# A change to a kernel

A Trainium2 kernel in raw Bass. Each change is traced through the code before it is run; then its result is given, and at the end why.

## The inputs

From the reference program:

~~~python
kernel_name = 'mk_seq_preln_d1_jaxref_r4_9b5737'
~~~

The reference program's inputs, by name, type and shape:

~~~text
L0_attn_x: float32 [8, 1024, 256]
L0_attn_mem: float32 [64, 256]
L0_attn_wq: float32 [256, 256]
L0_attn_wk: float32 [256, 256]
L0_attn_wv: float32 [256, 256]
L0_attn_wo: float32 [256, 256]
L0_attn_w1: float32 [1024, 256]
L0_attn_b1: float32 [1024]
L0_attn_w2: float32 [256, 1024]
L0_attn_b2: float32 [256]
L0_attn_lin1: float32 [256, 256]
L0_attn_lin2: float32 [256, 256]
L0_attn_alpha: float32 []
L0_attn_theta: float32 []
L0_ffn_gate_w: float32 [8, 256]
L0_ffn_gate_b: float32 [8]
L0_ffn_W1: float32 [8, 256, 1024]
L0_ffn_b1: float32 [8, 1024]
L0_ffn_W2: float32 [8, 1024, 256]
L0_ffn_b2: float32 [8, 256]
~~~

## The kernel

This version passes the check below. Parts that the changes do not touch are left out, as marked.

~~~python
import numpy as np
import concourse.bass as bass
from concourse import mybir
from concourse.alu_op_type import AluOpType as ALU
from contextlib import ExitStack
F32 = mybir.dt.float32
F32R = mybir.dt.float32r
BF16 = mybir.dt.bfloat16
I32 = mybir.dt.int32
U16 = mybir.dt.uint16
ACTF = mybir.ActivationFunctionType
AX = mybir.AxisListType
P = 128
B, S, D = 8, 1024, 256
# ... lines 15 to 157 left out
def attention_phase(nc, io, sems, shared, next_xT, next_b1, oT_out):
    with ExitStack() as ctx:
# ... lines 160 to 664 left out
                    rest_x(*u[1:])
            for a in TURNS:
                early, late = steps_at(a)
                for kind, *key in early + late:
                    if kind == "x":
                        rest_x(*key)
                if a - 1 in turns:
                    normalise(a - 1)
                if 0 <= a and a % GRP == 0 and a // GRP + 3 < NGRP:
                    root(a // GRP + 3)
                if a - 3 in turns and a - 3 < last:
                    halve_av(a - 3)
                if a - 1 in w1_turns:
                    rest_w1(w1_turns.index(a - 1))
        def sync(e):
            sp = Engine(e)
            def load_x(G):
                sp.wait_ge(*xn_made.at(G - 2))
                e.dma_start(x_g[G % 2][:], x_v[G]).then_inc(*x_in[G % 2](G))
            def store_xn(G):
                n = min(2, blocks(G))
                if G == MEM:
                    sp.wait_ge(*mem_in.at(0))
                else:
                    sp.wait_ge(*xn_made.at(G))
                for h in range((blocks(G) + 1) // 2):
                    e.dma_start(io["xn_d"][2 * G + h][:, 0:n, :], xn[slot(G)][:, 2 * h:2 * h + n, :]).then_inc(*xn_out[slot(G)](G, h))
            def store_xT(G, h):
                s, n = slot(G), min(2, blocks(G))
                cols = slice(2 * h * P, (2 * h + n) * P)
                sp.wait_ge(*xT_full.at(G, h))
                e.dma_start(io["xT_d"][2 * G + h][:, :, 0:n * P], xT[s][:, :, cols]).then_inc(*xT_out[s](G, h))
            def store_out(G):
                n = min(2, blocks(G))
                sp.wait_ge(*out_full.at(G, KC - 1))
                for h in range((blocks(G) + 1) // 2):
                    e.dma_start(io["oT_d"][2 * G + h][:, :, 0:n * P], oT[:, :, 2 * h * P:(2 * h + n) * P]).then_inc(*oT_out(G, h))
            load_x(0)
            e.dma_start(ident[:], io["ident"]).then_inc(*ident_in(0))
            e.dma_start(xn[slot(MEM)][:, 0, :], io["memp"]).then_inc(*mem_in(0))
            for n, k in enumerate(names):
                e.dma_start(staged[n], io[k + "T"].rearrange("(c p) n -> p c n", p=P)).then_inc(*w_in[k](0))
            load_x(1)
            e.dma_start(masks[:], io["masks"].rearrange("m p k -> p m k")).then_inc(*masks_in(0))
            store_xn(MEM)
            store_xn(0)
            load_x(2)
            for u in opening():
                if u[0] == "apply":
                    store_xn(u[1])
                    load_x(u[1] + 2)
                elif u[0] == "x":
                    store_xT(*u[1:])
            for a in TURNS:
                G, j = a // GRP + 3, a % GRP
                early, late = steps_at(a)
                for kind, *key in early + late:
                    if kind == "x":
                        store_xT(*key)
                if 0 <= a and G < NGRP and j == 2:
                    store_xn(G)
                if 0 <= a and G + 2 < NGRP and j == 3:
                    load_x(G + 2)
                for _, G, m in output_at(a):
                    if m == KC - 1 and G != NGRP - 1:
                        store_out(G)
                if a == NBLK - 4 * GRP + 3:
                    sp.wait_ge(*xn_made.at(NGRP - 2))
                    e.dma_start(shared.x[0][:], w1_v[:, 0]).then_inc(*w1_in[0](0))
                if a == NBLK - 3 * GRP + 1:
                    sp.wait_ge(*xn_made.at(NGRP - 1))
                    e.dma_start(shared.x[1][:], w1_v[:, 1]).then_inc(*w1_in[1](0))
                if a == NBLK - GRP:
                    for k, G in enumerate((NGRP - 2, NGRP - 1)):
                        sp.wait_ge(*xn_out[k].at(G, 1))
                        sp.wait_ge(*tx_done.at(G, 1))
                        e.dma_start(xn[k][:], w2T_v[:, 4 * k:4 * k + 4]).then_inc(*w2T_in[k](0))
                    sp.wait_ge(*xT_out[0].at(NGRP - 2, 1))
                    sp.wait_ge(*xT_low.at(NGRP - 2, 1))
                    e.dma_start(shared.pair_xT(0), io["xT_d"][0]).then_inc(*next_xT(0))
# ... lines 745 to 751 stand in the diff
            block.gpsimd(gpsimd)
            block.sync(sync)
        sems.give_back(made)
class Routed:
    def __init__(self, sb, sems):
        self.rows = [sb(f"xn2_{i}", [P, GRP, 2 * ROW], U16) for i in range(3)]
        self.slot = [sb(f"scatter_rows{i}", [P, TOPK, GRP], I32) for i in range(2)]
        self.ident = sb("r_ident", [P, P])
        self.w2 = sb("r_w2_h", [P, HC, D], F32R), sb("r_w2_l", [P, HC, D], F32R)
        self.out = [[Signal(sems, f"rows_out{k}{i}", [(C, j) for C in range(i, NCH, 3) for j in range(SIZES[C])], 16, new=True)
                     for i in range(3)] for k in range(TOPK)]
    def tails(self, C):
        return self.rows[C % 3][:, :, 2 * D:].bitcast(F32)
    def landed(self, k, C):
        return self.out[k][C % 3].at(C, SIZES[C] - 1) if C >= 0 else (self.out[k][0].sem, 0)
    def scatter(self, e, io, k, C):
        for j in range(SIZES[C]):
            e.indirect_dma_start(
                io["xbuf_d"][k], bass.IndirectOffsetOnAxis(ap=self.slot[C % 2][:, k, j:j + 1], axis=0), self.rows[C % 3][:, j], None,
                bounds_check=NSLOT - 1, oob_is_err=False).then_inc(*self.out[k][C % 3](C, j))
def blocks_of(p):
    return 2 if p < NPAIR else 1
PAIRS = NPAIR + 1
TILES = 2 * NPAIR + 1
ZBANKS = 4
def by_dma(g):
    return 4 <= g < 2 * NPAIR
def gradient_banks():
    z = [("z", g, i) for g in range(TILES) for i in range(2)]
    out = [("hT", g, i) for g in range(2) for i in range(2)] + [("pred", 0), ("dT", 0)]
    for p in range(1, PAIRS):
        g = 2 * p
        out += [("dT", p - 1)] if p >= 2 else []
        out += [("dh", g - 2 + b, i) for b in range(2) for i in range(2)]
        out += [("g2", p - 1, 0)]
        out += [("hT", g, i) for i in range(2) if not by_dma(g)]
        out += [("g2", p - 1, 1)]
        out += [("hT", g + 1, i) for i in range(2) if p < NPAIR and not by_dma(g + 1)]
        out += [("g2", p - 1, t) for t in (2, 3)]
        g1 = [("g1", p - 1, t) for t in range(4)]
        out += g1 + [("pred", p)] if p < NPAIR else [("pred", p)] + g1[:2] + [("dT", p)] + g1[2:]
    out += [("dh", TILES - 1, i) for i in range(2)] + [(k, NPAIR, t) for k in ("g2", "g1") for t in range(4)]
    out.append(("sums",))
    return z, out
def chunk_blocks(C):
    return slice(sum(SIZES[:C]), sum(SIZES[:C + 1]))
def chunk_pairs(C):
    return [(h, chunk_blocks(C).start // 2 + h) for h in range(SIZES[C] // 2)]
def final_pair(C):
    return SIZES[C] // 2 - 1
def parts_of(C):
    return [slice(0, 2), slice(2, 4)] if C == NCH - 1 else [slice(0, GRP)]
def final_part(C):
    return C, len(parts_of(C)) - 1
def columns(blocks):
    return slice(blocks.start * P, blocks.stop * P)
def load_chunk(e, io, shared, chunk_in, C):
    xT = shared.xT[C % 2][:].rearrange("p (k t) -> p k t", k=KC)
    for h, pair in chunk_pairs(C):
        e.dma_start(xT[:, :, 2 * h * P:(2 * h + 2) * P], io["xT_d"][pair]).then_inc(*chunk_in[C % 2](C, h))
def gradient_phase(nc, io, sems, shared, halves, g1, g2, b1n, b2n, first_xT, b1_in, oT_out, chunk_in):
    with ExitStack() as ctx:
        made = []
        def sb(name, shape, dt=F32):
            return ctx.enter_context(nc.sbuf_tensor(name, shape, dt))
        def ps(name, shape, dt=F32):
            return ctx.enter_context(nc.psum_tensor(name, shape, dt))
        def signal(name, events, step=1):
            made.append(Signal(sems, name, events, step))
            return made[-1]
        hf = [sb(f"h_full{i}", [P, HID]) for i in range(2)]
        rest = [sb("silu_rest", [P, HID]), shared.oT]
        sp = shared.x + [sb(f"silu_slope{i}", [P, HID]) for i in (2, 3)]
        w1h, w1l = shared.w1
        w2Th, w2Tl = shared.w2T()
        firsth, firstl = shared.first_halves()
        w2h, w2l = sb("w2_h", [P, KC, HID], F32R), sb("w2_l", [P, KC, HID], F32R)
        w1_v = io["w1T"].rearrange("(c p) n -> p c n", p=P)
        w2T_v = io["w2T"].rearrange("(c p) n -> p c n", p=P)
        w2_v = io["w2"].rearrange("(c p) n -> p c n", p=P)
# ... lines 832 to 859 left out
        block = [slice(0, P), slice(P, 2 * P)]
# ... lines 861 to 920 left out
        def tensor(e):
            pe = Engine(e)
            def forward(p, b):
                g = 2 * p + b
                h, l = (firsth, firstl) if g == 0 else (xTh[:, :, block[b]], xTl[:, :, block[b]])
# ... lines 926 to 954 left out
            def transpose_d(p):
# ... lines 956 to 958 left out
                for b in range(blocks_of(p)):
                    for m in range(KC):
                        i = e.transpose(acc[:, (2 * b + m) * P:(2 * b + m + 1) * P], dpf[:, m, block[b]], ident[:])
                i.then_inc(*dT_done(p))
            def backward(p, b):
                g = 2 * p + b
                for half, hc in enumerate(cols):
# ... lines 966 to 968 left out
                    matmul_split(e, bank("dh", g, half)[:], [(dTh[:, k, block[b]], dTl[:, k, block[b]]) for k in range(KC)],
# ... lines 970 to 1046 left out
        def scalar(e):
# ... lines 1048 to 1091 left out
            def join_words(g):
# ... lines 1093 to 1098 left out
                for half, hc in enumerate(cols):
                    ks = slice(4 * half, 4 * half + 4)
                    e.activation(hTh[:, ks, block[b]], hT_f[b][:, hc].rearrange("p (k t) -> p k t", k=4), ACTF.Copy).then_inc(*moved_high[b](g, half))
            def round_hT(p, b):
                g = 2 * p + b
                for half in range(2):
# ... lines 1105 to 1107 left out
                    e.activation(hTh[:, 4 * half:4 * half + 4, block[b]], src, ACTF.Copy).then_inc(*hT_high(g, half))
# ... lines 1109 to 1206 left out
        def vector(e):
# ... lines 1208 to 1238 left out
            def rest_hT(p, b):
                g = 2 * p + b
                for half in range(2):
# ... lines 1242 to 1244 left out
                    e.tensor_tensor(hTl[:, ks, block[b]], src, hTh[:, ks, block[b]], ALU.subtract).then_inc(*hT_low(g, half))
# ... lines 1246 to 1405 left out
        def gpsimd(e):
# ... lines 1407 to 1414 left out
            def rest_moved(g):
                b = g % 2
                for half, hc in enumerate(cols):
                    ks = slice(4 * half, 4 * half + 4)
                    pool.wait_ge(*moved_high[b].at(g, half))
                    e.tensor_tensor(hTl[:, ks, block[b]], hT_f[b][:, hc].rearrange("p (k t) -> p k t", k=4),
                                    hTh[:, ks, block[b]], ALU.subtract).then_inc(*moved_low[b](g, half))
# ... lines 1422 to 1446 left out
                slope(g)
                if p < NPAIR:
                    slope(g + 1)
                rest_dz(g - 2)
                rest_dz(g - 1)
                for b in range(blocks_of(p)):
                    if by_dma(g + b):
                        rest_moved(g + b)
                if by_dma(g + 1):
                    pool.wait_ge(*h_low_v.at(g + 1))
                sum_dz(g - 2)
                if p == NPAIR:
                    rest_h(g)
            sum_dz(TILES - 2)
            pool.wait_ge(*final_dz_low.at(1))
            sum_dz(TILES - 1)
            pool.wait_ge(*chunk_high.at(0))
            e.tensor_tensor(halves[1][:, 0:KC * T], shared.xT[0][:], halves[0][:, 0:KC * T], ALU.subtract)
        def sync(e):
            sp_ = Engine(e)
            def load_xT(p):
                n, s = blocks_of(p), p % 2
                sp_.wait_ge(*xT_low.at(p - 2))
                e.dma_start(xT_f[s][:, :, 0:n * P], io["xT_d"][p][:, :, 0:n * P]).then_inc(*xT_in[s](p))
            def load_xn(p):
                n, s = blocks_of(p), p % 2
                sp_.wait_ge(*xn_low.at(p - 2))
                e.dma_start(xn_f[s][:, 0:n], io["xn_d"][p][:, 0:n]).then_inc(*xn_in[s](p))
            def move_words(g):
                b = g % 2
                sp_.wait_ge(*words_made[b].at(g))
                sp_.wait_ge(*words_joined[b].at(g - 2))
                e.dma_start(wordsT[b][:], hT_f[b][:].bitcast(U16), transpose=True).then_inc(*words_moved[b](g))
            def load_oT(p):
                n, s = blocks_of(p), p % 2
                sp_.wait_ge(*dp_made.at(p - 2))
                sp_.wait_ge(*(oT_out.at(p // 2, p % 2) if p < NPAIR else oT_out.at(MEM, 0)))
                e.dma_start(oT_f[s][:, :, 0:n * P], io["oT_d"][p][:, :, 0:n * P]).then_inc(*oT_in[s](p))
            e.dma_start(ident[:], io["ident"]).then_inc(*ident_in(0))
            e.dma_start(row_scale[:], io["mem_scale"]).then_inc(*scale_in(0))
            e.dma_start(b2c[:], io["b2c"]).then_inc(*b2_in(0))
            load_xT(1)
            for h in range(2):
                e.dma_start(io["oT_d"][2 * (NGRP - 1) + h],
                            shared.oT[:].rearrange("p (k t) -> p k t", k=KC)[:, :, 2 * h * P:(2 * h + 2) * P]).then_inc(*oT_out(NGRP - 1, h))
            for k in range(2):
                e.dma_start(sp[2 + k][:], w2_v[:, k]).then_inc(*w2_in[k](0))
            for p in range(2):
                load_xn(p)
                load_oT(p)
            xbuf_rows = [x.rearrange("(p a) d -> p (a d)", p=P) for x in io["xbuf_d"]]
            width, parts_n = 2 * CLEAR * ROW, NSLOT // P // CLEAR
            sp_.wait_ge(*zeroed.at("g1"))
            sp_.wait_ge(*oT_in[1].at(1))
            for n in range(SLOTS // P // CLEAR):
                e.dma_start(xbuf_rows[n // parts_n][:, n % parts_n * width:(n % parts_n + 1) * width],
                            g1[:].rearrange("p a b -> p (a b)").bitcast(U16)[:, 0:width]).then_inc(*rows_out(n))
            e.dma_start(rates[:, 0:2], io["rates"]).then_inc(*rates_in(0))
            e.dma_start(b1c[:], io["b1c"]).then_inc(*b1c_in(0))
            load_xT(2)
            load_xn(2)
            for p in range(1, NPAIR):
                for g in (2 * p, 2 * p + 1):
                    if by_dma(g):
                        move_words(g)
                if p + 2 < PAIRS:
                    load_xT(p + 2)
                load_oT(p + 1)
                if p + 2 < PAIRS:
                    load_xn(p + 2)
            sp_.wait_ge(*dz_summed.at(TILES - 4))
            e.dma_start(old_sb[0], old[0][1]).then_inc(*old_in[0](0))
            sp_.wait_ge(*slope_made.at(TILES - 2))
            e.dma_start(old_sb[1], old[1][1]).then_inc(*old_in[1](0))
            sp_.wait_ge(*h_taken(TILES - 2))
            sp_.wait_ge(*h_rest(TILES - 2))
            e.dma_start(old_sb[2], old[2][1]).then_inc(*old_in[2](0))
            sp_.wait_ge(*xT_low.at(NPAIR))
            load_chunk(e, io, shared, chunk_in, 0)
            sp_.wait_ge(*slope_made.at(TILES - 1))
# ... lines 1527 to 1533 stand in the diff
            block_.gpsimd(gpsimd)
            block_.sync(sync)
        sems.give_back(made)
def merge_banks():
    out = []
    for C in range(NCH):
        out += [("gate2", C - 1, m) for m in range(KC) if C]
        out += [("gate1", C, m) for m in range(KC)] + [("om", C, m) for m in range(KC)]
    return out + [("gate2", NCH - 1, m) for m in range(KC)]
def merge_phase(nc, io, sems, shared, routed, halves, g1, g2, b1n, b2n, chunk_in, first_w1, first_w2):
    with ExitStack() as ctx:
        made = []
        def sb(name, shape, dt=F32):
            return ctx.enter_context(nc.sbuf_tensor(name, shape, dt))
        def ps(name, shape, dt=F32):
            return ctx.enter_context(nc.psum_tensor(name, shape, dt))
        def signal(name, events, step=1, new=False):
            made.append(Signal(sems, name, events, step, new))
            return made[-1]
        w1h, w1l = shared.w1
        w2h, w2l = routed.w2
        lin_f = [sb(f"lin_f{i}", [P, KC, D]) for i in range(2)]
        lin = [[t[:, n * KC * D:(n + 1) * KC * D].rearrange("p (k d) -> p k d", k=KC) for t in shared.keys] for n in range(2)]
        gate, gate_b = sb("gate_w", [P, KC, E]), sb("gate_bias", [P, E])
        ident, before_f = routed.ident, sb("m_before_f", [P, P])
        earlier, ones = sb("m_before", [P, P], BF16), sb("m_ones", [P, P], BF16)
        experts = sb("expert_ids", [P, E])
        neg_half = sb("m_neg_half", [P, GRP])
        counts = sb("expert_counts", [P, TOPK, E])
        xT_f = [t[:].rearrange("p (k t) -> p k t", k=KC) for t in shared.xT]
        oT = [sb(f"m_oT{i}", [P, KC, T]) for i in range(2)]
        x_t = [t[:].rearrange("p (k t) -> p k t", k=KC) for t in shared.x]
        (xTh, oTh), (xTl, oTl) = ([t[:, i * KC * T:(i + 1) * KC * T].rearrange("p (k t) -> p k t", k=KC)
                                   for i in range(2)] for t in halves)
        sig = [sb(f"m_sig{i}", [P, T]) for i in range(NZ)]
        hf = [sb(f"m_hf{i}", [P, T]) for i in range(NZ)]
        hh, hl = sb("m_hh", [P, HC, T], F32R), sb("m_hl", [P, HC, T], F32R)
        om = sb("memT", [P, KC, T])
        omh, oml = (t[:, 2 * KC * D:2 * KC * D + KC * T].rearrange("p (k t) -> p k t", k=KC) for t in shared.keys)
        ga, gb = sb("gate1", [P, KC, T]), sb("gate2", [P, KC, T])
        x1 = [sb("x1_0", [P, GRP, D]), shared.oT[:].rearrange("p (j d) -> p j d", j=GRP)]
        rows = routed.rows
        x2 = sb("xn2_full", [P, GRP, D])
        gate_c, ones_f = sb("gate_centred", [P, KC, E]), sb("m_ones_f", [P, P])
        stats, mv, rstd = sb("m_stats", [P, GRP, 6]), sb("m_mv", [P, GRP, 2]), sb("m_rstd", [P, 2, GRP])
        lg, below, pr = sb("logits", [P, GRP, E]), sb("logits_below", [P, GRP, E + TOPK]), sb("router_probs", [P, GRP, E + TOPK])
        sm = sb("router_sum", [P, 2, GRP])
        top, top_p = sb("router_top", [P, GRP, 8]), sb("router_top_p", [P, GRP, TOPK])
        spare = sb("m_spare", [P, 1])
        idx = sb("router_idx", [P, GRP, 8], mybir.dt.uint32)
        idf = sb("router_idf", [P, TOPK, GRP])
        hot = sb("router_hot", [P, GRP + 1, TOPK, E], BF16)
        pos_e, pos = sb("router_pos_e", [P, TOPK, GRP, E]), sb("router_pos", [P, TOPK, GRP])
        keep = sb("router_keep", [P, TOPK, GRP])
        slots, slots2 = sb("router_slot", [P, TOPK, GRP]), sb("router_slot2", [P, TOPK, GRP])
        sidx = routed.slot
        tokens = sb("token_numbers", [P, NBLK])
        ps_z = [ps(f"m_ps_z{i}", [P, T]) for i in range(NZ)]
        ps_o = [ps(f"m_ps_o{i}", [P, T]) for i in range(2)]
        ps_r = ps("m_ps_r", [P, GRP, D])
        ps_s = ps("m_ps_s", [P, 512])
        ps_l, ps_c = ps_s[:, 0:GRP * E], ps_s[:, GRP * E:]
        x1_v = io["out"].rearrange("(b p) d -> p b d", p=P)
        use = merge_banks()
        turn = {u: n for n, u in enumerate(use)}
        kinds = {k: [u[1:] for u in use if u[0] == k] for k in ("gate1", "gate2", "om")}
        chunks = range(NCH)
        hidden_of = [(C, t) for C in chunks for t in range(HC)]
        own = [range(i, NCH, 2) for i in range(2)]
        n_hot = TOPK * E
        tails = [(C, n) for C in chunks for n in range(len(parts_of(C)))]
        gate_in, gate_b_in, ident_in, before_in, experts_in, tokens_in = (
            signal(f"m_{n}_in", [0], 16) for n in ("gate", "gate_b", "ident", "before", "experts", "tokens"))
        lin_in = [signal(f"lin_in{n}", [0], 16) for n in range(2)]
        oT_in = [signal(f"m_oT_in{i}", [(C, h) for C in own[i] for h, _ in chunk_pairs(C)], 16) for i in range(2)]
        x_in, x1_out = ([signal(f"m_{n}{i}", own[i], 16) for i in range(2)] for n in ("x_in", "x1_out"))
        z_done = signal("m_z_done", hidden_of)
        gate1_done, gate2_done, om_done = (signal(f"m_{k}_done", kinds[k]) for k in ("gate1", "gate2", "om"))
        merged_T, logits_done = (signal(n, tails) for n in ("merged_T", "logits_done"))
        gate_summed = signal("gate_summed", [0])
# ... lines 1614 to 2135 left out
            router(NCH - 1)
            choose_experts(NCH - 1)
            shift(NCH - 1)
            norm_apply(NCH - 1, 1)
            weigh(NCH - 1)
            dispatch(NCH - 1)
            dve.wait_ge(*e_w1_high.at(KC - 1))
            e.tensor_tensor(w1l[:, :, 0:HID // 2], g1[:, :, 0:HID // 2], w1h[:, :, 0:HID // 2], ALU.subtract)
        def gpsimd(e):
            pool = Engine(e)
            def rest_hidden(C, t):
                pool.wait_ge(*h_high.at(C, t))
                N = SIZES[C] * P
                e.tensor_tensor(hl[:, t, 0:N], hf[(HC * C + t) % NZ][:, 0:N], hh[:, t, 0:N], ALU.subtract).then_inc(*h_low(C, t))
            def root(C, n):
                blocks = parts_of(C)[n]
                pool.wait_ge(*var_made.at(C, n))
                pool.wait_ge(*const_set.at(1))
                e.tensor_tensor(rstd[:, 1, blocks], rstd[:, 0, blocks], neg_half[:, blocks], ALU.pow).then_inc(*rstd_made(C, n))
            def scatter(C, k):
                pool.wait_ge(*placed.at(C, 7))
                pool.wait_ge(*numbered.at(*final_part(C)))
                pool.wait_ge(*x2_split.at(*final_part(C)))
                routed.scatter(e, io, k, C)
            e.memset(ones[:], 1.0).then_inc(*const_set(0))
            e.memset(neg_half[:], -0.5).then_inc(*const_set(1))
            e.memset(counts[:], 0.0).then_inc(*const_set(2))
            for C in range(3):
                i = e.memset(routed.tails(C), 0.0)
            i.then_inc(*const_set(3))
            e.memset(ones_f[:], 1.0).then_inc(*const_set(4))
            e.memset(hot[:, GRP], 0.0).then_inc(*const_set(5))
            for C in chunks:
                for t in range(HC - 1):
                    rest_hidden(C, t)
                if C >= 1:
                    root(C - 1, 0)
                if C >= 2:
                    for k in range(TOPK):
                        scatter(C - 2, k)
            scatter(NCH - 2, 0)
            for n in range(2):
                root(NCH - 1, n)
            scatter(NCH - 1, 0)
        def sync(e):
            sp = Engine(e)
            def load_oT(C):
                sp.wait_ge(*merged.at(*final_part(C - 2)))
                for h, pair in chunk_pairs(C):
                    e.dma_start(oT[C % 2][:, :, 2 * h * P:(2 * h + 2) * P], io["oT_d"][pair]).then_inc(*oT_in[C % 2](C, h))
            def load_x(C):
                sp.wait_ge(*x_added.at(C - 2))
                e.dma_start(x_t[C % 2], io["xT"][C]).then_inc(*x_in[C % 2](C))
            def store_x1(C):
                sp.wait_ge(*x1_made.at(*final_part(C)))
                e.dma_start(x1_v[:, chunk_blocks(C)], x1[C % 2][:, 0:SIZES[C]]).then_inc(*x1_out[C % 2](C))
            load_oT(0)
            load_x(0)
            e.dma_start(gate[:], io["gateT"].rearrange("(c p) n -> p c n", p=P)).then_inc(*gate_in(0))
            e.dma_start(gate_b[:], io["gate_b"]).then_inc(*gate_b_in(0))
            e.dma_start(ident[:], io["ident"]).then_inc(*ident_in(0))
            e.dma_start(before_f[:], io["before"]).then_inc(*before_in(0))
            e.dma_start(experts[:], io["experts"]).then_inc(*experts_in(0))
            e.dma_start(tokens[:], io["tokens"]).then_inc(*tokens_in(0))
            for n, k in enumerate(("lin1", "lin2")):
                e.dma_start(lin_f[n][:], io[k + "T"].rearrange("(c p) n -> p c n", p=P)).then_inc(*lin_in[n](0))
            for C in chunks:
                if C + 1 < NCH:
                    load_oT(C + 1)
                if C >= 1:
                    store_x1(C - 1)
                if C + 1 < NCH:
                    load_x(C + 1)
                if C == 0:
                    e.dma_start(g1[:], io["W1"][0].rearrange("(c p) n -> p c n", p=P)).then_inc(*first_w1(0))
                    sp.wait_ge(*w2_low.at(1))
                    e.dma_start(g2[:], io["W2"][0].rearrange("(c p) n -> p c n", p=P)).then_inc(*first_w2(0))
                if C + 2 < NCH:
                    sp.wait_ge(*xT_low.at(C))
                    load_chunk(e, io, shared, chunk_in, C + 2)
# ... lines 2216 to 2222 stand in the diff
            block.gpsimd(gpsimd)
            block.sync(sync)
        sems.give_back(made)
ROUNDS = TOPK * E
def expert_phase(nc, io, sems, shared, routed, s1, s2, w1_in, w2_in):
    with ExitStack() as ctx:
        made = []
        def sb(name, shape, dt=F32):
            return ctx.enter_context(nc.sbuf_tensor(name, shape, dt))
        def ps(name, shape, dt=F32):
            return ctx.enter_context(nc.psum_tensor(name, shape, dt))
        def signal(name, events, step=1, new=False):
            made.append(Signal(sems, name, events, step, new))
            return made[-1]
        ident, b1 = routed.ident, sb("e_b1", [P, E, HC])
        b2 = sb("e_b2", [P, E, D])
        w1h, w1l = shared.w1
        w2h, w2l = routed.w2
        tail = [sb(f"slot_tail{i}", [P, SB, ROW - D]) for i in range(2)]
        words = [sb(f"slot_words{i}", [P, 2 * KC, CAP], U16) for i in range(2)]
        xf = sb("slotsT_full", [P, KC, CAP])
        first_words = words[0][:].rearrange("p a t -> p (a t)").rearrange("p (b n) -> p b n", b=SB)
        first_rows = xf[:].rearrange("p k t -> p (k t)").rearrange("p (b d) -> p b d", b=SB)
        xh, xl = sb("slotsT_h", [P, KC, CAP], F32R), sb("slotsT_l", [P, KC, CAP], F32R)
        hf = [sb(f"e_hf{i}", [P, CAP]) for i in range(NHF)]
        hh, hl = sb("e_hh", [P, HC, CAP], F32R), sb("e_hl", [P, HC, CAP], F32R)
        ys = sb("e_ys", [P, SB, D])
        rows = sb("token_rows", [P, SB, D])
        empty = sb("slot_empty", [P, SB])
        token = [sb(f"slot_token{i}", [P, SB], I32) for i in range(2)]
        prob = [sb(f"slot_prob{i}", [P, SB]) for i in range(2)]
        ps_z = [ps(f"e_ps_z{i}", [P, 2, 512]) for i in range(2)]
        ps_x = ps("e_ps_x", [P, 4 * D])
        ps_y = [ps(f"e_ps_y{i}", [P, 512]) for i in range(2)]
        x_v = [x.rearrange("(i b p) d -> i p b d", b=SB, p=P) for x in io["xbuf_d"]]
        first, others = ([0, 1], [2, 3], [4]), ([0, 1, 2, 3], [4])
        groups = [others if i else first for i in range(ROUNDS)]
        rounds = range(ROUNDS)
        ups = [(i, t) for i in rounds for t in range(HC)]
        halves_of = [(i, k) for i in rounds for k in range(2)]
        groups_of = [(i, n) for i in rounds for n in range(len(groups[i]))]
        rows_of = [(i, b) for i in rounds for b in range(SB)]
        b1_in, b2_in = (signal(f"e_{n}_in", [0], 16) for n in ("b1", "b2"))
        slots_in = [signal(f"slots_in{i}", [(r, b) for r in range(i or 2, ROUNDS, 2) for b in range(SB)], 16) for i in range(2)]
        first_in = [signal(f"first_slots_in{b}", [0], 16) for b in range(SB)]
        tail_in = [signal(f"slot_tail_in{i}", range(i, ROUNDS, 2), 16) for i in range(2)]
        rows_in, rows_out = (signal(n, rows_of, 16, new=True) for n in ("token_rows_in", "token_rows_out"))
        first_T, up_done, y_done = signal("e_first_T", range(len(groups[0]))), signal("up_done", ups), signal("e_y_done", rows_of)
        rows_made = signal("e_rows_made", rows_of)
        empty_made, token_made, prob_made = (signal(n, rounds) for n in ("empty_made", "token_made", "prob_made"))
        w1_low, w2_low = signal("e_w1_low", halves_of[2:]), signal("e_w2_low", halves_of)
        xT_low, h_high, h_low = signal("e_xT_low", groups_of), signal("e_h_high", ups), signal("e_h_low", ups)
        y_made = signal("y_made", rows_of)
        w1_high, w2_high = signal("e_w1_high", halves_of[2:]), signal("e_w2_high", halves_of[2:])
        joined, xT_high, h_full = signal("e_joined", groups_of[len(groups[0]):]), signal("e_xT_high", groups_of), signal("e_h_full", ups)
        first_w1_low = signal("e_first_w1_low", [0])
        cleared = signal("e_cleared", [0])
        by_act, by_dve = (0, 2, 4), (1, 3)
        act_joined, dve_joined = signal("e_act_joined", by_act), signal("e_dve_joined", by_dve)
        def before(i, t, n):
            return ups[HC * i + t - n] if HC * i + t >= n else (-1, 0)
        def final_group(i):
            return i, len(groups[i]) - 1
        def slots_of(i, n):
            bs = groups[i][n]
            return slice(bs[0] * P, (bs[-1] + 1) * P)
        def first_bank(n):
            return ps_x[:, 2 * D * n:] if n < 2 else ps_y[0]
        def first_view(n):
            bs = groups[0][n]
            src = first_bank(n)[:, 0:KC * len(bs) * P].rearrange("p (a m t) -> p m a t", m=KC, t=P)
            return slice(bs[0], bs[-1] + 1), src
        def turn(i, b):
            return ps_y[(SB * i + b) % 2][:, 0:D]
        def tensor(e):
            pe = Engine(e)
            def transpose_first(n):
                bs, out = groups[0][n], first_bank(n)
                for a, b in enumerate(bs):
                    pe.wait_ge(*(act_joined.at(b) if b in by_act else dve_joined.at(b)))
# ... lines 2303 to 2457 left out
                    if i and t in (1, 3):
                        rest_w2(i, t // 2)
                if i + 1 < ROUNDS:
                    rest_w1(i + 1)
                add_bias(i, 0)
                weigh(i, 0)
                add_bias(i, 1)
                weigh(i, 1)
                if i + 1 < ROUNDS:
                    rest_slots(i + 1, 0)
                for b in range(2, SB):
                    add_bias(i, b)
                if i + 1 < ROUNDS:
                    slot_tokens(i + 1)
                weigh(i, 2)
                weigh(i, 3)
                if i + 1 < ROUNDS:
                    rest_slots(i + 1, 1)
                weigh(i, 4)
        def gpsimd(e):
            pool = Engine(e)
            def gather(i):
                pool.wait_ge(*token_made.at(i))
                pool.wait_ge(*cleared.at(0))
                pool.wait_ge(*y_made.at(i - 1, SB - 1))
                pool.wait_ge(*rows_out.at(i - 1, SB - 1))
                for b in range(SB):
                    e.indirect_dma_start(
                        rows[:, b], None, io["out"], bass.IndirectOffsetOnAxis(ap=token[i % 2][:, b:b + 1], axis=0),
                        bounds_check=NT - 1, oob_is_err=False).then_inc(*rows_in(i, b))
            def scatter(i):
                for b in range(SB):
                    pool.wait_ge(*y_made.at(i, b))
                    e.indirect_dma_start(
                        io["out"], bass.IndirectOffsetOnAxis(ap=token[i % 2][:, b:b + 1], axis=0), ys[:, b], None,
                        bounds_check=NT - 1, oob_is_err=False).then_inc(*rows_out(i, b))
            for C in range(NCH - 2, NCH):
                routed.scatter(e, io, 1, C)
            e.memset(rows[:], 0.0).then_inc(*cleared(0))
            for i in rounds:
                gather(i)
                scatter(i)
        def sync(e):
            sp = Engine(e)
            def load_slots(i):
                if i == 2:
                    for b in by_act:
                        sp.wait_ge(*act_joined.at(b))
                    for b in by_dve:
                        sp.wait_ge(*dve_joined.at(b))
                if i >= 3:
                    sp.wait_ge(*joined.at(*final_group(i - 2)))
                sp.wait_ge(*prob_made.at(i - 2))
                for C in range(NCH - 3, NCH):
                    sp.wait_ge(*routed.landed(i // E, C))
                x = x_v[i // E][i % E]
                for b in range(SB):
                    if i:
                        e.dma_start(words[i % 2][:, :, b * P:(b + 1) * P], x[:, b, 0:2 * D], transpose=True).then_inc(*slots_in[i % 2](i, b))
                    else:
                        e.dma_start(first_words[:, b], x[:, b, 0:2 * D]).then_inc(*first_in[b](0))
                e.dma_start(tail[i % 2][:].bitcast(U16), x[:, :, 2 * D:]).then_inc(*tail_in[i % 2](i))
            def load_w1(i):
                sp.wait_ge(*w1_low.at(i - 1, KC - 1))
                if i == 1:
                    sp.wait_ge(*first_w1_low.at(0))
                e.dma_start(s1[:], io["W1"][i % E].rearrange("(c p) n -> p c n", p=P)).then_inc(*w1_in(i))
            def load_w2(i):
                sp.wait_ge(*w2_low.at(i - 1, 1))
                e.dma_start(s2[:], io["W2"][i % E].rearrange("(c p) n -> p c n", p=P)).then_inc(*w2_in(i))
            load_slots(0)
            e.dma_start(b1[:], io["eb1"]).then_inc(*b1_in(0))
            e.dma_start(b2[:], io["eb2"]).then_inc(*b2_in(0))
            load_slots(1)
            load_w1(1)
            load_w2(1)
            for i in rounds:
                if i and i + 1 < ROUNDS:
                    load_w2(i + 1)
                if i + 2 < ROUNDS:
# ... lines 2538 to 2544 stand in the diff
            block.gpsimd(gpsimd)
            block.sync(sync)
        sems.give_back(made)
def build(nc, io):
    io["xn_d"] = nc.dram_tensor("xn_d", [NPAIR + 1, P, 2, D], F32).ap()
    io["xT_d"] = nc.dram_tensor("xT_d", [NPAIR + 1, P, KC, 2 * P], F32).ap()
    io["oT_d"] = nc.dram_tensor("oT_d", [NPAIR + 1, P, KC, 2 * P], F32).ap()
    io["xbuf_d"] = [nc.dram_tensor(f"xbuf_d{k}", [NSLOT, 2 * ROW], U16).ap() for k in range(TOPK)]
    with ExitStack() as ctx:
        def sb(name, shape, dt=F32):
            return ctx.enter_context(nc.sbuf_tensor(name, shape, dt))
        sems = Semaphores(nc, ctx)
        shared = Shared(sb)
        next_xT, next_b1 = Signal(sems, "next_xT", [0], 16), Signal(sems, "next_b1", [0], 16)
        chunk_in = [Signal(sems, f"chunk_in{i}", [(C, h) for C in range(i, NCH, 2) for h, _ in chunk_pairs(C)], 16) for i in range(2)]
        w1_in, w2_in = Signal(sems, "e_w1_in", range(TOPK * E), 16), Signal(sems, "e_w2_in", range(TOPK * E), 16)
        oT_out = Signal(sems, "oT_out", [(G, h) for G in (MEM, *range(NGRP)) for h in range((blocks(G) + 1) // 2)], 16)
        attention_phase(nc, io, sems, shared, next_xT, next_b1, oT_out)
        g1, g2 = sb("new_w1T", [P, KC, HID]), sb("new_w2T", [P, HC, D])
        b1n, b2n = sb("new_b1", [P, HC]), sb("new_b2", [P, KC])
        halves = [sb(f"halves_{k}", [P, HC * 2 * P], F32R) for k in ("h", "l")]
        gradient_phase(nc, io, sems, shared, halves, g1, g2, b1n, b2n, next_xT, next_b1, oT_out, chunk_in)
        routed = Routed(sb, sems)
        merge_phase(nc, io, sems, shared, routed, halves, g1, g2, b1n, b2n, chunk_in, w1_in, w2_in)
        expert_phase(nc, io, sems, shared, routed, g1, g2, w1_in, w2_in)
def window_masks():
    q, k = np.arange(P)[:, None], np.arange(P)[None]
    masks = np.full((3, P, 2 * P), -1e30, np.float32)
    masks[0, :, :P][k > q] = 0
    masks[0, :, P:][k <= q] = 0
    masks[1] = masks[0]
    masks[1, :, :P - NMEM] = -1e30
    masks[2, :, :P][(k >= P - NMEM) & (k <= q)] = 0
    return masks
def layouts(a):
    t = np.ascontiguousarray
    io = {"x": a["L0_attn_x"].reshape(NT, D), "memp": np.zeros((P, D), np.float32)}
    io["xT"] = t(a["L0_attn_x"].reshape(NCH, T, KC, P).transpose(0, 3, 2, 1))
    io["memp"][P - NMEM:] = a["L0_attn_mem"]
    for k in ("wq", "wk", "wv", "wo", "w1", "w2", "lin1", "lin2"):
        io[k + "T"] = t(a["L0_attn_" + k].T)
    io["w2"], io["b1"] = a["L0_attn_w2"], t(np.broadcast_to(a["L0_attn_b1"], (P, HID)))
    io["b1c"] = t(a["L0_attn_b1"].reshape(HC, P).T)
    io["b2c"] = t(a["L0_attn_b2"].reshape(KC, P).T)
    io["rates"] = np.empty((P, 2), np.float32)
    io["rates"][:, 0], io["rates"][:, 1] = a["L0_attn_alpha"], a["L0_attn_theta"]
    io["gateT"] = t(a["L0_ffn_gate_w"].T)
    io["gate_b"] = t(np.broadcast_to(a["L0_ffn_gate_b"], (P, E)))
    io["W1"], io["W2"] = a["L0_ffn_W1"], a["L0_ffn_W2"]
    io["eb1"] = t(a["L0_ffn_b1"].reshape(E, HC, P).transpose(2, 0, 1))
    io["eb2"] = t(np.broadcast_to(a["L0_ffn_b2"], (P, E, D)))
    io["ident"] = np.eye(P, dtype=np.float32)
    io["masks"] = window_masks()
    io["before"] = np.triu(np.ones((P, P), np.float32), 1)
    io["tokens"] = t(1 + np.arange(NT, dtype=np.float32).reshape(NBLK, P).T)
    io["experts"] = t(np.broadcast_to(np.arange(E, dtype=np.float32), (P, E)))
    io["mem_scale"] = np.zeros((P, P), np.float32)
    io["mem_scale"][:, P - NMEM:] = B
    return io
def kernel(**inputs):
    import concourse.bacc as bacc
    from concourse.bass_utils import run_bass_kernel_spmd
    arrays = layouts({k: np.asarray(v) for k, v in inputs.items()})
    nc = bacc.Bacc("TRN2", target_bir_lowering=False, num_devices=1)
    io = {k: nc.dram_tensor("in_" + k, v.shape, F32, kind="ExternalInput").ap() for k, v in arrays.items()}
    io["out"] = nc.dram_tensor("out", [NT, D], F32, kind="ExternalOutput").ap()
    build(nc, io)
    r = run_bass_kernel_spmd(nc, [{"in_" + k: v for k, v in arrays.items()}], core_ids=[0])
    return r.results[0]["out"].reshape(B, S, D)
~~~

## The check

Each version is built for the chip and then run in the instruction-level simulator with its race detector on. The run must end, and the outputs must be finite and agree with the reference within bounds. A version can fail by a data race, a semaphore race, a deadlock, NaN or inf, wrong values, a read of memory that it has not written, or a refusal by the build. The simulator fills memory that was never written with NaN and refuses most reads of bytes that still belong to an earlier tile.

## Change 1, to the kernel above

~~~diff
--- before.py
+++ after.py
@@ -745,7 +745,7 @@
                     sp.wait_ge(*xT_out[1].at(NGRP - 1, 1))
                     sp.wait_ge(*xT_low.at(NGRP - 1, 1))
                     e.dma_start(shared.xT[1][:], io["b1"]).then_inc(*next_b1(0))
-        with nc.Block() as block:
+        with nc.Block(no_gpsimd_drain=True) as block:
             block.tensor(tensor)
             block.scalar(scalar)
             block.vector(vector)
@@ -1527,7 +1527,7 @@
             e.dma_start(old_sb[3], old[3][1]).then_inc(*old_in[3](0))
             sp_.wait_ge(*seeded.at(TILES - 1, 1))
             load_chunk(e, io, shared, chunk_in, 1)
-        with nc.Block() as block_:
+        with nc.Block(no_gpsimd_drain=True) as block_:
             block_.tensor(tensor)
             block_.scalar(scalar)
             block_.vector(vector)
@@ -2216,7 +2216,7 @@
             store_x1(NCH - 1)
             for C in (NCH - 1, NCH - 2):
                 sp.wait_ge(*x1_out[C % 2].at(C))
-        with nc.Block() as block:
+        with nc.Block(no_gpsimd_drain=True) as block:
             block.tensor(tensor)
             block.scalar(scalar)
             block.vector(vector)
@@ -2538,7 +2538,7 @@
                     load_w1(i + 2)
                     load_slots(i + 2)
             sp.wait_ge(*rows_out.at(ROUNDS - 1, SB - 1))
-        with nc.Block() as block:
+        with nc.Block(no_gpsimd_drain=True) as block:
             block.tensor(tensor)
             block.scalar(scalar)
             block.vector(vector)
~~~

### Trace

1. The diff has four hunks, and each one changes only how a Block is opened.
   - Hunk 1, attention_phase: `nc.Block()` becomes `nc.Block(no_gpsimd_drain=True)`. It bears on GpSimd work still unfinished at the end of attention.
   - Hunk 2, gradient_phase: the same, for `block_`. GpSimd's last write there goes to `halves[1]`.
   - Hunk 3, merge_phase: the same. GpSimd's last work is `scatter(NCH - 1, 0)`, on `routed.out[0]`.
   - Hunk 4, expert_phase: the same. GpSimd's last work is the round's `scatter(i)`, on `rows_out`.
   - No shape, index, buffer, bank, wait or increment in a body changes.

2. What can be lost is an order at a phase's end: phase N+1 reuses SBUF released by the ExitStack, and `sems.give_back(made)` returns semaphores. Vector, Scalar, Tensor and Sync keep whatever end they had. So the candidates are GpSimd instructions whose completion no printed wait covers.

3. Attention end. The printed GpSimd turns end with `normalise(a - 1)`, `root`, `halve_av` and `rest_w1`. Their bodies are left out. Sync waits `xT_low.at(NGRP - 1, 1)` and `tx_done` before it reloads those tiles. The printed lines do not show whether `rest_w1`'s last write is covered by a wait inside the phase.

4. Gradient end. The last GpSimd instruction is `e.tensor_tensor(halves[1][:, 0:KC * T], shared.xT[0][:], halves[0][:, 0:KC * T], ALU.subtract)`. It carries no `then_inc`. Merge views the same bytes as `xTl`, index 0 of `halves[1]`, for chunk 0. Its reader is on another engine and can only be ordered through the block's end. Question: does that end still cover the subtract?

5. Two things could provide the order: a separate GpSimd drain, which the flag names, and the all-engine barrier that separates blocks. The Trainium skill, in PSUM — Partial Sum Buffer, says an increment on a trailing nop does not signal completion, while one on a drain does. A barrier made of drains therefore orders the subtract even when an extra GpSimd drain is gone. All-engine barriers in this stack are built as leader and follower drain plus wait on five engines. With that form, GpSimd's arrival follows the completion of its compute, and merge's first PE instruction follows the arrival. The builder's Block code is not printed, so this rests on the barrier's documented form and remains the main exposure.

6. The other work a GpSimd drain could cover is software-generated DMA. In attention and gradient every printed transfer is issued by sync, for example `load_chunk(e, io, shared, chunk_in, 1)`. Printed GpSimd code there has only elementwise operations.

7. Merge end. After `scatter(NCH - 2, 0)` and the two roots comes `scatter(NCH - 1, 0)`, with SIZES[NCH-1] indirect DMAs. They read `self.rows[C % 3]` and `self.slot[C % 2]`, and increment `self.out[0][C % 3]`. These tensors and signals belong to `Routed`, made by the outer `sb` and with `new=True`. They are not in `made`, so neither their memory nor their semaphores is released. Transfers may cross the boundary.

8. First expert reads: `load_slots(0)` loops C from NCH-3 to NCH-1 and waits `routed.landed(0, C)`, once per each of the three row signals. That covers all k=0 scatters before `first_words` or `tail` is loaded. For k=1 the last two chunks are issued in the expert phase, and `load_slots(i)` with i // E = 1 waits their signals. Chunk 0 to NCH-3 are covered because each signal counts cumulatively.

9. Merge's GpSimd memsets increment `const_set(0)` to `const_set(5)`, and `rest_hidden` increments `h_low`. Last `root(NCH - 1, 1)` increments `rstd_made`, needed by `norm_apply(NCH - 1, 1)`. The consumers sit inside the phase, so `give_back` sees finished increments.

10. Expert end. Middle rounds: `gather(i)` waits `rows_out.at(i - 1, SB - 1)`. Last round: five scatters each increment by 16, and sync ends with `sp.wait_ge(*rows_out.at(ROUNDS - 1, SB - 1))`. The full cumulative count is required, so `out` is written before the program ends, with no drain required.

11. Weighing. No DMA depends on the removed drain: steps 7, 8 and 10 give explicit waits. The riskiest access is the unsignalled subtract into `halves[1]`, read in merge. It is closed if the block's closing barrier still drains each engine, as its form indicates; otherwise the detector would report a data race there first. The forecast is a pass, with that race as the main alternative.

Verdict before the run: it passes the check (chance of passing: 64 in 100).

### Result

The version failed with a data race.

~~~text
RaceCondition: Single-core race (core 0)
READ(halves_l) without proper synchronization with prior op WRITE(halves_l) which is Pool instruction #575, but this READ is only synchronized with Pool instructions through #574.
Prior Instruction I-18524 :  PL TensorTensor wait:S[chunk_high_77]>=1 out=[dt.float32r@halves_l_set:[[2048, 128], [1, 1024]]] in=[dt.float32@shared_xT0_set:[[1024, 128], [1, 1024]], dt.float32r@halves_h_set:[[2048, 128], [1, 1024]]] op=AluOpType.subtract 
Current Instruction I-18992 :  PE Matmult out=[dt.float32@m_ps_z0_set:[[512, 128], [1, 512]]] in=[dt.float32r@halves_l_set:[[2048, 128], [1, 512]], dt.float32r@w1_h_set:[[2048, 128], [1, 128]]] start_tensor_calc=False stop_tensor_calc=False tile_size=(128, 128) tile_position=(0, 0) 
~~~

## Trying a fix

Steps 4 and 11 name this fault: Pool instruction #575 is the unsignalled subtract into `halves[1]` (`halves_l`); PE's matmul into `m_ps_z0` is covered only through #574. Hunk 2 set it off. One increment, awaited by sync before the block ends, supplies the missing completion without restoring the drain.

~~~diff
--- before.py
+++ after.py
@@ -1462,5 +1462,5 @@
             sum_dz(TILES - 1)
             pool.wait_ge(*chunk_high.at(0))
-            e.tensor_tensor(halves[1][:, 0:KC * T], shared.xT[0][:], halves[0][:, 0:KC * T], ALU.subtract)
+            e.tensor_tensor(halves[1][:, 0:KC * T], shared.xT[0][:], halves[0][:, 0:KC * T], ALU.subtract).then_inc(*first_chunk_low(0))
         def sync(e):
             sp_ = Engine(e)
@@ -1528,4 +1528,6 @@
             sp_.wait_ge(*seeded.at(TILES - 1, 1))
             load_chunk(e, io, shared, chunk_in, 1)
+            sp_.wait_ge(*first_chunk_low.at(0))
+        first_chunk_low = signal("first_chunk_low", [0])
         with nc.Block(no_gpsimd_drain=True) as block_:
             block_.tensor(tensor)
~~~

Sync reaches the block's end only after the subtract has completed, so merge's first matmul should be ordered behind it through the barrier. The wait closes no cycle: chunk 0 is loaded before it. One more semaphore is taken and given back, which may shift merge's assignments, and an unsignalled GpSimd access in left-out lines could still show. The clean run up to this read makes attention's end unlikely to be faulty. Chance of passing: 80 in 100.

The patched version passed the check.

The run confirms that one increment and sync's wait remove the race with the flag kept on all four blocks; the patched version was not run on a chip. It cures the fault. It takes one more semaphore until `sems.give_back(made)`, and sync now stays in the gradient block until the subtract is done. No hunk was tested alone.

## Why change 1 failed

The rule is that an engine's last compute instruction in a block is ordered before another engine's conflicting accesses in the next block only by a completion that is waited on, be it the instruction's own, that of a later compute instruction of its engine, or that of a drain. It comes from the message together with the Trainium skill, PSUM — Partial Sum Buffer: the sequencer waits for dispatch, not completion. Before the change, the GpSimd drain at the end of `block_` protected these lines. Without it a chip may let PE read before the Q7 cores have written.

The trace in hindsight. Step 5 went wrong. It took the exact exposure found in step 4 and closed it with "A barrier made of drains therefore orders the subtract even when an extra GpSimd drain is gone". That assumed a second GpSimd drain inside the closing barrier, taken from a description of another layer's barriers, while the diff's own flag says `no_gpsimd_drain`. With the named drain removed, nothing printed orders the subtract before merge's reads of `halves`.

Step 11 repeated the assumption with "as its form indicates", though it did name the race as the alternative. Steps 7, 8 and 10 agree with the patched version, which keeps the flag on the merge and expert blocks.

To carry over. When a change drops an engine's drain at a block's end, take that engine's last instructions in the block and check that each is covered by an increment, its own or, between compute instructions, that of a later one of its engine, that is waited on before another engine reads what it wrote or overwrites what it read or wrote. For a compute instruction, where no such increment is waited on and no other drain of that engine follows before those accesses, the drain was the only order and it is lost.
